# A change to a kernel

A Trainium2 kernel in raw Bass. Each change is traced through the code before it is run; then its result is given, and at the end why.

## The inputs

The reference program's inputs, by name, type and shape:

~~~text
x: float32 [128, 64, 1024]
itok_B_0_7: int32 [128]
itok_B_2182_4065: int32 [128]
itok_B_78_3631: int32 [128]
_lenS: int32 [128]
L0_cond_W_sess: float32 [8, 64, 128]
L0_cond_b_sess: float32 [8, 128]
L0_cond_W2: float32 [128, 64]
L0_cond_b2: float32 [64]
L1_cond_log_dt: float32 [64]
L1_cond_C: float32 [64, 64, 2]
L1_cond_log_A_real: float32 [64, 64]
L1_cond_A_imag: float32 [64, 64]
L1_cond_D: float32 [64]
~~~

## The kernel

This version passes the check below. Parts that the changes do not touch are left out, as marked.

~~~python
import math
from contextlib import ExitStack
import concourse.bass as bass
from concourse import mybir
ALU = mybir.AluOpType
ACT = mybir.ActivationFunctionType
AX_X = mybir.AxisListType.X
F32 = mybir.dt.float32
F16 = mybir.dt.float16
I32 = mybir.dt.int32
P = 128
SCALE = 256.0
UNSCALE = 1.0 / (SCALE * SCALE)
MAGIC = 12582912.0
TWO_PI_PARTS = (6.28125, 0.0019353071795864769)
LN2_PARTS = (0.693359375, -2.12194440054691e-04)
PI_BELOW = 3.1415925
def build_cond_residual(
    nc: bass.Bass,
    x: bass.AP,
    session_ids: bass.AP,
    seq_lens: bass.AP,
# ... lines 23 to 34 left out
):
    B, H, T = x.shape
    S, _, HID = W_sess.shape
    N = A_imag.shape[1]
    assert B == P and HID == P and 2 * H == P and 2 * N == P
    HALF = T // 2
    PAIRS = B // 2
    NB = T // P
    TA = TB = 32
    LOW, HIGH = 4, 8
    TIMES = 2 * (LOW + HIGH)
    assert TA * TB == T and HALF == 512 and LOW * HIGH == TA == TB
    KROW = T + P
    x1_dram = nc.dram_tensor("x1_scratch", (H, B, T), F32).ap()
    k_scratch = nc.dram_tensor("k_halves", (2, H, KROW), F16)
    k_dram = k_scratch.ap()
    NX = 8
    NS = 4
    NT = 4
    AHEAD = 2
    with ExitStack() as ctx:
        def sb(name, shape, dt):
            return ctx.enter_context(nc.sbuf_tensor(name, shape, dt))
        def sem(name):
            return ctx.enter_context(nc.semaphore(name))
        psum = ctx.enter_context(nc.psum_tensor("psum", [P, 8, HALF], F32))
        ident = sb("ident", [P, P], F32)
        iota_t = sb("iota_t", [P, T], F32)
        chan_of_part = sb("chan_of_part", [P, 1], F32)
        part_index = sb("part_index", [P, 1], F32)
# ... lines 65 to 87 left out
        zeros16 = sb("zeros16", [H, P], F16)
# ... lines 89 to 100 left out
        low = sb("low", [P, 4, H, LOW], F32)
        gmat = sb("gmat", [P, H, TA], F32)
        emat = sb("emat", [P, H, TB], F32)
        outer = sb("outer", [P, H, TA], F32)
        is_top = sb("is_top", [P, 1], F32)
        is_bottom = sb("is_bottom", [P, 1], F32)
        k_hi = sb("k_hi", [TA, H, TB], F16)
        k_lo = sb("k_lo", [TA, H, TB], F16)
        d_all = sb("d_all", [TA, H], F32)
        is_last = sb("is_last", [TA, 1], F32)
        d_last = sb("d_last", [TA, H], F32)
        xt = sb("xt", [P, NX, T], F32)
        xs = sb("xs", [P, NS, 2, T], F16)
        hid = sb("hid", [P, 2, 2, T], F32)
        tmp = sb("tmp", [P, T], F32)
        toep = sb("toep", [P, NT, 2, T], F16)
        u_hi = sb("u_hi", [P, 2, NB, P], F16)
        u_lo = sb("u_lo", [P, 2, NB, P], F16)
        ys = sb("ys", [P, 2, T], F32)
        s_ids = sem("s_ids")
        s_par = sem("s_par")
        s_wraw = sem("s_wraw")
        s_small = sem("s_small")
        s_iota = sem("s_iota")
        s_ident0 = sem("s_ident0")
# ... lines 126 to 139 left out
        s_inv = sem("s_inv")
        s_pool = sem("s_pool")
        s_parC = sem("s_parC")
        s_trig = sem("s_trig")
        s_gmat = sem("s_gmat")
        s_kmm = sem("s_kmm")
        s_ksplit = sem("s_ksplit")
        s_kstored = sem("s_kstored")
        x_loaded = [sem(f"x_loaded{n}") for n in range(NX)]
        x1_stored = [sem(f"x1_stored{n}") for n in range(NX)]
        scale_copied = sem("scale_copied")
        hi_by_act = [sem(f"hi_by_act{j}") for j in range(2)]
        hi_by_pool = sem("hi_by_pool")
# ... lines 153 to 161 left out
        u_hi_done = sem("u_hi_done")
        u_split = sem("u_split")
        conv_done = sem("conv_done")
        y_scaled = sem("y_scaled")
        out_ready = sem("out_ready")
        mask_ready = sem("mask_ready")
        act_passed = sem("act_passed")
        pool_passed = sem("pool_passed")
        dve_passed = sem("dve_passed")
        tmp_done = sem("tmp_done")
        def hid_banks(j):
            return psum[:, 2 * j:2 * j + 2, :]
        def mlp_banks(s):
            return psum[:, 4 + 2 * (s % 2):6 + 2 * (s % 2), :]
        def flat(banks):
            return banks.rearrange("p a n -> p (a n)")
        def turn_bank(q):
            return psum[:, q, :]
        def y_banks(h):
            return psum[:, 2 + 2 * (h % 2):4 + 2 * (h % 2), :].rearrange("p a n -> p (a n)")
        mask = psum[:, 6:8, :].rearrange("p a n -> p (a n)")
        small_col = {}
        def sm(name):
            if name not in small_col:
                small_col[name] = len(small_col)
            return small[:, small_col[name], :]
        kpsum = psum[0:TA, 4:8, :].rearrange("p a n -> p (a n)").rearrange("p (h b) -> p h b", b=TB)
        STEPS = PAIRS // NX
        K_STEP = 5
        RECIPROCAL_STEP = 1
        POOL_TURN = 3
        POOL_PAIR = POOL_TURN * NX
        CSTEPS = H // NX
        block = ctx.enter_context(nc.Block())
        @block.sync
        def _(sp):
            for ap, src in ((sid_i, session_ids), (cnt_i, channel_counts), (seq_i, seq_lens)):
                sp.dma_start(ap[:], src.partition_broadcast(P)).then_inc(s_ids, 16)
            sp.dma_start(len_i[:], conv_lens.rearrange("(b a) -> b a", a=1)).then_inc(s_ids, 16)
            for j in range(2):
                sp.dma_start(ws_raw[j * H:(j + 1) * H, :, :], W_sess.rearrange("s c d -> c s d")).then_inc(s_wraw, 16)
            def load_x(p, slot):
                sp.dma_start(xt[:, slot, :], x[bass.ds(2 * p, 2)].rearrange("b c t -> (b c) t")).then_inc(x_loaded[slot], 16)
            def store_x1(p, slot):
                for j in range(2):
                    sp.dma_start(x1_dram[:, bass.ds(2 * p + j, 1), :].rearrange("c b t -> (c b) t"),
                                 xt[j * H:(j + 1) * H, slot, :]).then_inc(x1_stored[slot], 16)
            def stage1_step(i, first, last):
                for s in range(NX):
                    p = i * NX + s
                    sp.wait_ge(x1_ready, p + 1)
                    store_x1(p, s)
                    if not (last and s > 0):
                        nxt = (s + NX - 1) % NX
                        if not (first and s == 0):
                            sp.wait_ge(x1_stored[nxt], 32 * (i + (1 if s > 0 else 0)))
                            load_x(p + NX - 1, nxt)
                    if last and 0 < s <= NT:
                        load_toeplitz(s - 1, s - 1)
            def store_kernel():
                sp.wait_ge(s_zeros, 1)
                sp.wait_ge(s_ksplit, 2)
                for half, src in enumerate((k_hi, k_lo)):
                    sp.dma_start(k_dram[half, :, 0:T].rearrange("h (a b) -> a h b", b=TB), src[:]).then_inc(s_kstored, 16)
                    sp.dma_start(k_dram[half, :, T:KROW], zeros16[:]).then_inc(s_kstored, 16)
            def load_toeplitz(h, slot):
                row = k_dram[:, bass.ds(h, 1), :]
                sp.dma_start(toep[:, slot % NT, :, :], bass.AP(k_scratch, row.offset, [[1, P], [H * KROW, 2], [1, T]])
                             ).then_inc(t_loaded[slot % NT], 16)
            for s in range(NX):
                load_x(s, s)
            stage1_step(0, True, False)
            with sp.Fori(1, K_STEP + 1) as i:
                stage1_step(i, False, False)
            store_kernel()
            with sp.Fori(K_STEP + 1, STEPS - 1) as i:
                stage1_step(i, False, False)
            sp.wait_ge(s_kstored, 64)
            stage1_step(STEPS - 1, False, True)
            def load_channel(h, slot):
                sp.dma_start(xt[:, slot, :], x1_dram[bass.ds(h, 1)].rearrange("a b t -> (a b) t")).then_inc(c_loaded[slot], 16)
            def store_out(h, slot):
                sp.dma_start(out[:, bass.ds(h, 1), :].rearrange("b a t -> (b a) t"), xt[:, slot, :]).then_inc(out_stored[slot], 16)
            def stage2_step(i, first, last):
                for s in range(NX):
                    h = i * NX + s
                    sp.wait_ge(out_ready, h + 1)
                    store_out(h, s)
                    if not (last and s > 0) and not (first and s == 0):
                        nxt = (s + NX - 1) % NX
                        sp.wait_ge(out_stored[nxt], 16 * (i + (1 if s > 0 else 0)))
                        load_channel(h + NX - 1, nxt)
                    if not (last and s + NT >= NX):
                        load_toeplitz(h + NT, s)
# ... lines 256 to 282 left out
            def link(ins):
                done[0] += 1
                ins.then_inc(s_pool, 1)
                pool.wait_ge(s_pool, done[0])
# ... lines 287 to 318 left out
            def over_times(v):
                return (v.unsqueeze(2).to_broadcast([P, H, TIMES]), times[:].unsqueeze(1).to_broadcast([P, H, TIMES]))
# ... lines 321 to 336 left out
            def over_high(dst, high):
                shape = [P, H, HIGH, LOW]
                spread_low = lambda t: t.unsqueeze(2).to_broadcast(shape)
                spread_high = lambda t: t[:, :, high].unsqueeze(3).to_broadcast(shape)
                split = lambda t: t.rearrange("p h (x y) -> p h x y", y=LOW)
                mul(split(dst), spread_low(u), spread_high(tab_c))
                link(mul(split(outer[:]), spread_low(v), spread_high(tab_im)))
                return add(dst, dst, outer[:])
# ... lines 345 to 391 left out
            def copy_scales(i):
                nc.gpsimd.tensor_copy(scale_now[:], channel_scale[:, bass.ds(i * NX, NX)]).then_inc(scale_copied, 1)
            def split_hi(i, s):
                p = i * NX + s
                pool.wait_ge(x_loaded[s], 16 * (i + 1))
                pool.wait_ge(h_ready, 2 * (p - NS) + 2)
                if s == 0:
                    pool.wait_ge(scale_copied, i - POOL_TURN + 1)
                pool.sem_inc(pool_passed, 1)
                nc.gpsimd.tensor_scalar(xs[H:P, s % NS, 1, :], xt[H:P, s, :], scale_now[H:P, s:s + 1], 1.0,
                                        ALU.mult, ALU.mult).then_inc(hi_by_pool, 1)
            def step(i, first):
                if not first:
                    pool.wait_ge(hi_by_pool, NX * i - POOL_PAIR)
                copy_scales(i)
                for s in range(NX):
                    split_hi(i, s)
# ... lines 409 to 412 left out
        def _(act):
            act.dma_start(bs_sb[:], b_sess).then_inc(s_small, 16)
            for ap, src in ((par[:, 0:N], log_A_real), (par[:, N:2 * N], A_imag),
                            (par[:, 2 * N:4 * N], C.rearrange("h n z -> h (n z)")), (ex[:, 0, :], log_dt.partition_broadcast(P))):
                act.dma_start(ap, src).then_inc(s_par, 16)
            act.dma_start(w2_sb[:], W2).then_inc(s_small, 16)
            for j in range(2):
                act.dma_start(b2_col[j * H:(j + 1) * H, :], b2.rearrange("(s a) -> s a", a=1)).then_inc(s_small, 16)
            act.dma_start(d_all[:], D.partition_broadcast(TA)).then_inc(s_small, 16)
            def split_hi(i, s, j, first):
                p = i * NX + s
                q = slice(j * H, (j + 1) * H)
                act.wait_ge(x_loaded[s], 16 * (i + 1))
                if not (first and s < NS):
                    act.wait_ge(h_ready, 2 * (p - NS) + 2)
                act.sem_inc(act_passed, 1)
                nc.scalar.activation(xs[q, s % NS, j, :], xt[q, s, :], ACT.Copy,
                                     scale=channel_scale[q, bass.ds(p, 1)]).then_inc(hi_by_act[j], 1)
            def step(i, first, last):
                for s in range(NX):
                    p = i * NX + s
                    for j in range(2):
                        act.wait_ge(h_ready, 2 * p + j + 1)
                        if j == 0 and not (first and s < 2):
                            act.wait_ge(o_ready, p - 1)
                        act.sem_inc(act_passed, 1)
                        nc.scalar.activation(hid[:, s % 2, j, :], flat(hid_banks(j)), ACT.Gelu,
                                             bias=bias_all[:, bass.ds(2 * p + j, 1)],
                                             scale=UNSCALE).then_inc(gelu_done, 1)
                        over, slot = divmod(s + AHEAD + 1, NX)
                        static = isinstance(i, int)
                        if not (last and over) and (j == 0 or static and p + AHEAD + 1 < POOL_PAIR):
                            split_hi(i + over, slot, j, first and not over)
# ... lines 446 to 448 left out
            for s in range(AHEAD + 1):
                for j in range(2):
                    split_hi(0, s, j, True)
            act.wait_ge(s_bias, 1)
            step(0, True, False)
            act.wait_ge(s_re, 1)
            nc.scalar.activation(sm("t_step"), sm("re"), ACT.Tanh, scale=0.5).then_inc(s_trig, 1)
            act.wait_ge(s_tables, 1)
            nc.scalar.activation(tab_re[:], tab_re[:], ACT.Exp).then_inc(s_trig, 1)
            one = LOW - 2
            nc.scalar.activation(sm("sin_half"), tab_im[:, :, one], ACT.Sin, scale=0.5).then_inc(s_trig, 1)
            nc.scalar.activation(sm("sin"), tab_im[:, :, one], ACT.Sin).then_inc(s_trig, 1)
            nc.scalar.activation(tab_c[:], tab_im[:], ACT.Sin, scale=0.5).then_inc(s_trig, 1)
            act.wait_ge(s_trig, 5)
            nc.scalar.activation(tab_im[:], tab_im[:], ACT.Sin).then_inc(s_trig, 1)
            for i in range(1, POOL_TURN):
                step(i, False, False)
            with act.Fori(POOL_TURN, STEPS - 1) as i:
                step(i, False, False)
            step(STEPS - 1, False, True)
            def split_hi(i, s, first):
                h = i * NX + s
                for q in range(2):
                    act.wait_ge(turned, 2 * h + q + 1)
                    if q == 0 and not (first and s < 2):
                        act.wait_ge(conv_done, h - 1)
                    nc.scalar.activation(u_hi[:, s % 2, q * (NB // 2):(q + 1) * (NB // 2), :].rearrange("p k b -> p (k b)"),
                                         turn_bank(q), ACT.Copy, scale=SCALE).then_inc(u_hi_done, 1)
            def unscale(h, s, first):
                act.wait_ge(conv_done, h + 1)
                if not (first and s < 2):
                    act.wait_ge(out_ready, h - 1)
                y = y_banks(s)
                nc.scalar.activation(ys[:, s % 2, :], bass.AP(y.tensor, y.offset + T - 1, [y.ap[0], [-1, T]]), ACT.Copy, scale=UNSCALE).then_inc(y_scaled, 1)
            def step2(i, first, last):
                for s in range(NX):
                    if s < NX - 1:
                        split_hi(i, s + 1, first)
                    elif not last:
                        split_hi(i + 1, 0, False)
                    unscale(i * NX + s, s, first)
            split_hi(0, 0, True)
            step2(0, True, False)
            with act.Fori(1, CSTEPS - 1) as i:
                step2(i, False, False)
            step2(CSTEPS - 1, False, True)
        @block.vector
        def _(dve):
            chain = [0]
            def link(ins):
                chain[0] += 1
                ins.then_inc(s_chain, 1)
                dve.wait_ge(s_chain, chain[0])
            V = nc.vector
            V.memset(zeros16[:], 0.0).then_inc(s_zeros, 1)
            dve.wait_ge(s_par, 64)
            c_parts = par[:, 2 * N:4 * N].rearrange("h (n z) -> h n z", z=2)
            for k, v in enumerate((par[:, 0:N], par[:, N:2 * N], c_parts[:, :, 0], c_parts[:, :, 1])):
                ins = V.tensor_copy(par2[:, k], v.unsqueeze(1).to_broadcast([H, 2, N]))
            ins.then_inc(s_par2, 1)
            dve.wait_ge(s_iota, 6)
            V.tensor_scalar(is_bottom[:], part_index[:], float(N), None, ALU.is_ge)
            V.tensor_scalar(is_top[:], part_index[:], float(N), None, ALU.is_lt)
            V.tensor_scalar(is_last[:], part_index[0:TA, :], float(TA - 1), None, ALU.is_equal)
            dve.wait_ge(s_parT, 1)
            V.tensor_copy(parT[:], psum[:, 6, 0:4 * H].rearrange("p (k h) -> p k h", k=4)).then_inc(s_parC, 1)
            dve.wait_ge(s_ids, 64)
            V.tensor_copy(chan_of_part[0:H, :], part_index[0:H, :])
            V.tensor_scalar(chan_of_part[H:P, :], part_index[H:P, :], float(-H), None, ALU.add)
            V.tensor_copy(sid_f[:], sid_i[:])
# ... lines 519 to 525 left out
            link(V.tensor_copy(seq_min_i[:], seq_min[:, 0:1]))
            V.tensor_scalar(onehot[:], sid_f[0:S, :], part_index[0:S, 0:1], None, ALU.is_equal).then_inc(s_onehot, 1)
            V.tensor_scalar(w_offset_f[:], sid_f[0:1, :], float(S - 1), 0.0, ALU.min, ALU.max)
            link(V.tensor_scalar(live[:], cnt_f[:], chan_of_part[:, 0:1], SCALE, ALU.is_gt, ALU.mult))
            V.tensor_scalar(w_offset[:], w_offset_f[:], 2.0 * HID, None, ALU.mult).then_inc(s_offset, 1)
            for j in range(2):
                q = slice(j * H, (j + 1) * H)
                ins = V.tensor_copy(channel_scale[q, :], live[q, :].rearrange("p (n j) -> p n j", j=2)[:, :, j])
            ins.then_inc(s_scale, 1)
            dve.wait_ge(s_wraw, 32)
            link(V.tensor_scalar(w_tab[:, :, 0, :], ws_raw[:], SCALE, None, ALU.mult))
            V.scalar_tensor_tensor(out=w_tab[:, :, 1, :], in0=ws_raw[:], scalar=SCALE, in1=w_tab[:, :, 0, :],
                                   op0=ALU.mult, op1=ALU.subtract).then_inc(s_wsplit, 1)
            dve.wait_ge(s_biasmm, 1)
            V.tensor_copy(bias_all[:], psum[:, 7, 0:B]).then_inc(s_bias, 1)
            def reciprocals():
                dve.wait_ge(s_abs2, 1)
                dve.wait_ge(s_trig, 1)
                link(V.tensor_scalar(sm("one_minus_t"), sm("t_step"), -1.0, 1.0, ALU.mult, ALU.add))
                V.reciprocal(sm("inv"), sm("abs2"))
                V.reciprocal(sm("inv_t"), sm("one_minus_t")).then_inc(s_inv, 1)
            def split_kernel():
                dve.wait_ge(s_small, 80)
                link(V.tensor_scalar(d_last[:], d_all[:], 1.0, is_last[:, 0:1], ALU.add, ALU.mult))
                dve.wait_ge(s_kmm, 1)
                link(V.tensor_tensor(kpsum[:, :, TB - 1], kpsum[:, :, TB - 1], d_last[:], ALU.add))
                V.tensor_scalar(k_hi[:], kpsum, SCALE, None, ALU.mult).then_inc(s_ksplit, 1)
                dve.wait_ge(s_ksplit, 1)
                V.scalar_tensor_tensor(out=k_lo[:].rearrange("p h b -> p (h b)"), in0=kpsum.rearrange("p h b -> p (h b)"),
                                       scalar=SCALE, in1=k_hi[:].rearrange("p h b -> p (h b)"),
                                       op0=ALU.mult, op1=ALU.subtract).then_inc(s_ksplit, 1)
            def split_lo(i, s, by_pool):
                p = i * NX + s
                for j in range(2):
                    q = slice(j * H, (j + 1) * H)
                    other = slice((1 - j) * H, (2 - j) * H)
                    if j == 1 and by_pool:
                        dve.wait_ge(hi_by_pool, p - POOL_PAIR + 1)
                    else:
                        dve.wait_ge(hi_by_act[j], p + 1)
                    V.scalar_tensor_tensor(out=xs[other, s % NS, j, :], in0=xt[q, s, :],
                                           scalar=channel_scale[q, bass.ds(p, 1)],
                                           in1=xs[q, s % NS, j, :], op0=ALU.mult, op1=ALU.subtract).then_inc(x_split, 1)
            def add_mlp(i, s, masked):
                p = i * NX + s
                dve.wait_ge(o_ready, p + 1)
                if not masked:
                    V.scalar_tensor_tensor(out=xt[:, s, :], in0=flat(mlp_banks(s)), scalar=b2_col[:, 0:1],
# ... lines 574 to 580 left out
                V.scalar_tensor_tensor(out=tmp[:], in0=iota_t[:], scalar=seq_pair[:, bass.ds(p, 1)],
                                       in1=tmp[:], op0=ALU.is_lt, op1=ALU.mult).then_inc(tmp_done, 1)
                dve.wait_ge(tmp_done, 2 * p + 2)
                V.tensor_tensor(xt[:, s, :], xt[:, s, :], tmp[:], ALU.add).then_inc(x1_ready, 1)
            def step(i, last, masked):
                for s in range(NX):
                    over, slot = divmod(s + AHEAD, NX)
                    if not (last and over):
                        split_lo(i + over, slot, not isinstance(i, int) or i + over >= POOL_TURN)
                    add_mlp(i, s, masked)
            def stage1(masked):
                for s in range(AHEAD):
                    split_lo(0, s, False)
                for i in range(RECIPROCAL_STEP):
                    step(i, False, masked)
                reciprocals()
                for i in range(RECIPROCAL_STEP, K_STEP):
                    step(i, False, masked)
                split_kernel()
                with dve.Fori(K_STEP, STEPS - 1) as i:
                    step(i, False, masked)
                step(STEPS - 1, True, masked)
            shortest = dve.value_load(seq_min_i[0:1, 0:1])
            before = chain[0]
            with dve.If(shortest < T):
                stage1(True)
            chain[0] = before
            with dve.Else():
                stage1(False)
            dve.wait_ge(x1_ready, PAIRS)
            V.tensor_scalar(mask, iota_t[:], len_f[:, 0:1], None, ALU.is_lt).then_inc(mask_ready, 1)
            dve.wait_ge(mask_ready, 1)
            def split_u(i, s):
                h = i * NX + s
                for q in range(2):
                    blocks = slice(q * (NB // 2), (q + 1) * (NB // 2))
                    dve.wait_ge(u_hi_done, 2 * h + q + 1)
                    V.scalar_tensor_tensor(out=u_lo[:, s % 2, blocks, :].rearrange("p k b -> p (k b)"),
                                           in0=turn_bank(q), scalar=SCALE,
                                           in1=u_hi[:, s % 2, blocks, :].rearrange("p k b -> p (k b)"),
                                           op0=ALU.mult, op1=ALU.subtract).then_inc(u_split, 1)
            def finish(h, s):
                dve.wait_ge(y_scaled, h + 1)
                dve.sem_inc(dve_passed, 1)
                V.copy_predicated(xt[:, s, :], mask.bitcast(I32), ys[:, s % 2, :]).then_inc(out_ready, 1)
            def step2(i, last):
                for s in range(NX):
                    if s < NX - 1:
                        split_u(i, s + 1)
                    elif not last:
                        split_u(i + 1, 0)
                    finish(i * NX + s, s)
            split_u(0, 0)
            with dve.Fori(0, CSTEPS - 1) as i:
                step2(i, False)
            step2(CSTEPS - 1, True)
        @block.tensor
        def _(pe):
            M = nc.tensor.matmul
            pe.wait_ge(s_par2, 1)
            pe.wait_ge(s_ident, 1)
            for k in range(4):
                ins = nc.tensor.transpose(psum[:, 6, k * H:(k + 1) * H], par2[:, k].rearrange("h a n -> h (a n)"),
                                          ident[0:H, 0:H])
            ins.then_inc(s_parT, 1)
            pe.wait_ge(s_small, 80)
            pe.wait_ge(s_onehot, 1)
            M(psum[:, 7, 0:B], bs_sb[:], onehot[:], start=True, stop=True).then_inc(s_biasmm, 1)
            w_flat = w_tab[:].rearrange("p s h d -> p (s h d)")
            def offsets(i):
                _, values = nc.values_load_multi_w_load_instructions(
                    w_offset[0:1, bass.ds(i * 2 * NX, 2 * NX)], engines=[mybir.EngineType.PE],
                    min_val=0, max_val=(S - 1) * 2 * HID,
                    skip_runtime_bounds_check_because="w_offset is clamped to the table where it is made")
                return values
            def hidden(i, s, j, first, at):
                p = i * NX + s
                pe.wait_ge(x_split, 2 * p + j + 1)
                if not (first and s == 0):
                    pe.wait_ge(gelu_done, 2 * (p - 1) + j + 1)
                for bank in range(2):
                    cols = slice(bank * HALF, (bank + 1) * HALF)
                    for half in range(2):
                        ins = M(hid_banks(j)[:, bank, :], w_flat[:, bass.ds(at[2 * s + j] + half * HID, HID)],
                                xs[:, s % NS, j, cols], start=(half == 0), stop=(half == 1))
                ins.then_inc(h_ready, 1)
            def output(p, s, first):
                pe.wait_ge(gelu_done, 2 * p + 2)
                if not first:
                    pe.wait_ge(x1_ready, p - 1)
                for bank in range(2):
                    for j in range(2):
                        ins = M(mlp_banks(s)[j * H:(j + 1) * H, bank, :], w2_sb[:],
                                hid[:, s % 2, j, bank * HALF:(bank + 1) * HALF], start=True, stop=True)
                ins.then_inc(o_ready, 1)
            def step(i, first, behind_kernel):
                at = offsets(i)
                for s in range(NX):
                    for j in range(2):
                        hidden(i, s, j, first, at)
                    if s == 1 and behind_kernel:
                        pe.wait_ge(s_ksplit, 2)
                    if not (s == 0 and (first or behind_kernel)):
                        output(i * NX + s - 1, (s - 1) % NX, first and s < 3)
            pe.wait_ge(s_offset, 1)
            pe.wait_ge(s_wsplit, 1)
            step(0, True, False)
            with pe.Fori(1, K_STEP) as i:
                step(i, False, False)
            output(K_STEP * NX - 1, NX - 1, False)
            pe.wait_ge(s_gmat, 1)
            pe.wait_ge(x1_ready, K_STEP * NX)
            for h in range(H):
                ins = M(kpsum[:, h, :], gmat[:, h, :], emat[:, h, :], start=True, stop=True)
            ins.then_inc(s_kmm, 1)
            step(K_STEP, False, True)
            with pe.Fori(K_STEP + 1, STEPS) as i:
                step(i, False, False)
            output(PAIRS - 1, NX - 1, False)
            def turn(i, s, first):
                h = i * NX + s
                pe.wait_ge(c_loaded[s], 16 * (i + 1))
                for q in range(2):
                    if not (first and s == 0):
                        pe.wait_ge(u_split, 2 * (h - 1) + q + 1)
                    for b in range(NB // 2):
                        k = q * (NB // 2) + b
                        ins = nc.tensor.transpose(turn_bank(q)[:, b * P:(b + 1) * P], xt[:, s, k * P:(k + 1) * P], ident[:])
                    ins.then_inc(turned, 1)
            def conv(i, s, first):
                h = i * NX + s
                pe.wait_ge(t_loaded[s % NT], 16 * (i * (NX // NT) + s // NT + 1))
                pe.wait_ge(u_split, 2 * h + 2)
                if not (first and s < 2):
                    pe.wait_ge(y_scaled, h - 1)
                y = y_banks(s)
                for k in range(NB):
                    for u, half in ((u_hi, 0), (u_hi, 1), (u_lo, 0)):
                        for bank in range(2):
                            begin, end = bank * HALF, min(T - k * P, (bank + 1) * HALF)
                            if begin >= end:
                                continue
                            ins = M(y[:, begin:end], u[:, s % 2, k, :], toep[:, s % NT, half, k * P + begin:k * P + end],
                                    start=(k == 0 and u is u_hi and half == 0),
                                    stop=(k == NB - 1 - bank * NB // 2 and u is u_lo))
                ins.then_inc(conv_done, 1)
            def step2(i, first, last):
                for s in range(NX):
                    if s < NX - 1:
                        turn(i, s + 1, first)
                    elif not last:
                        turn(i + 1, 0, False)
                    conv(i, s, first)
            pe.wait_ge(x1_ready, PAIRS)
            pe.wait_ge(mask_ready, 1)
            turn(0, 0, True)
            step2(0, True, False)
            with pe.Fori(1, CSTEPS - 1) as i:
                step2(i, False, False)
            step2(CSTEPS - 1, False, True)
_INS = ['x', 'itok_B_0_7', 'itok_B_2182_4065', 'itok_B_78_3631', '_lenS', 'L0_cond_W_sess', 'L0_cond_b_sess',
        'L0_cond_W2', 'L0_cond_b2', 'L1_cond_log_dt', 'L1_cond_C', 'L1_cond_log_A_real', 'L1_cond_A_imag', 'L1_cond_D']
_OUTS = [((128, 64, 1024), 'float32')]
def kernel(**inputs):
# ... lines 745 to 750 left out
    for name in _INS:
        a = _np.ascontiguousarray(inputs[name])
        arrays[f"in_{name}_dram"] = a
        args.append(nc.dram_tensor(f"in_{name}_dram", a.shape, _mybir.dt.from_np(a.dtype), kind="ExternalInput").ap())
    for i, (shape, dtype) in enumerate(_OUTS):
        dt = _mybir.dt.from_np(_np.dtype(dtype))
        args.append(nc.dram_tensor(f"out_{i}_dram", shape, dt, kind="ExternalOutput").ap())
# ... lines 758 to 762 left out
~~~

## The check

Each version is built for the chip and then run in the instruction-level simulator with its race detector on. The run must end, and the outputs must be finite and agree with the reference within bounds. A version can fail by a data race, a semaphore race, a deadlock, NaN or inf, wrong values, a read of memory that it has not written, or a refusal by the build. The simulator fills memory that was never written with NaN and refuses most reads of bytes that still belong to an earlier tile. The race detector takes semaphore waits and drains, with what follows from them, as order. Queue order serves between TensorE's matmuls and transposes, except in the row-tile case below; on another engine it does not order a compute instruction's write after an earlier compute instruction's read, whatever the distance. It also counts as data races, when nothing orders them, two engines on one PSUM bank and 32-partition quadrant, reads included; two matmuls from different row tiles of one tiling mode into one bank and quadrant; and two Pool instructions in which different Q7 cores both read or both write the same 16 partitions, the cores being counted from each operand's start partition. A wait on an engine's compute instruction covers its earlier compute instructions. Most reads of SBUF or PSUM bytes last written under another tensor's name are refused, padding included.

## Change 1, to the kernel above

~~~diff
--- before.py
+++ after.py
@@ -44,10 +44,14 @@
     LOW, HIGH = 4, 8
     TIMES = 2 * (LOW + HIGH)
     assert TA * TB == T and HALF == 512 and LOW * HIGH == TA == TB
-    KROW = T + P
+    Q = T // 4
+    K_COLS = T - Q
+    TW = 2 * K_COLS
+    KROW = TW + P
     x1_dram = nc.dram_tensor("x1_scratch", (H, B, T), F32).ap()
+    k_dram = nc.dram_tensor("k_bounce", (H, T), F32).ap()
     k_scratch = nc.dram_tensor("k_halves", (2, H, KROW), F16)
-    k_dram = k_scratch.ap()
+    halves_dram = k_scratch.ap()
     NX = 8
     NS = 4
     NT = 4
@@ -104,19 +108,23 @@
         outer = sb("outer", [P, H, TA], F32)
         is_top = sb("is_top", [P, 1], F32)
         is_bottom = sb("is_bottom", [P, 1], F32)
-        k_hi = sb("k_hi", [TA, H, TB], F16)
-        k_lo = sb("k_lo", [TA, H, TB], F16)
-        d_all = sb("d_all", [TA, H], F32)
-        is_last = sb("is_last", [TA, 1], F32)
-        d_last = sb("d_last", [TA, H], F32)
+        k_raw = sb("k_raw", [TA, H, TB], F32)
+        k_early = sb("k_early", [H, K_COLS], F32)
+        k_rows = sb("k_rows", [H, 2, K_COLS], F32)
+        k_hi = sb("k_hi", [H, 2, K_COLS], F16)
+        k_lo = sb("k_lo", [H, 2, K_COLS], F16)
+        d_col = sb("d_col", [H, 1], F32)
         xt = sb("xt", [P, NX, T], F32)
         xs = sb("xs", [P, NS, 2, T], F16)
         hid = sb("hid", [P, 2, 2, T], F32)
         tmp = sb("tmp", [P, T], F32)
-        toep = sb("toep", [P, NT, 2, T], F16)
-        u_hi = sb("u_hi", [P, 2, NB, P], F16)
-        u_lo = sb("u_lo", [P, 2, NB, P], F16)
-        ys = sb("ys", [P, 2, T], F32)
+        toep = sb("toep", [P, NT, 2, TW], F16)
+        u_hi = xs[:, 0, :, :].rearrange("p s (k b) -> p s k b", b=P)
+        u_lo = xs[:, 1, :, :].rearrange("p s (k b) -> p s k b", b=P)
+        v_hi = xs[:, 2, :, 0:Q]
+        v_lo = xs[:, 3, :, 0:Q]
+        v32 = hid[:, 1, :, 0:Q]
+        ys = hid[:, 0, :, :]
         s_ids = sem("s_ids")
         s_par = sem("s_par")
         s_wraw = sem("s_wraw")
@@ -143,6 +151,9 @@
         s_trig = sem("s_trig")
         s_gmat = sem("s_gmat")
         s_kmm = sem("s_kmm")
+        s_kraw = sem("s_kraw")
+        s_kbounce = sem("s_kbounce")
+        s_krow = sem("s_krow")
         s_ksplit = sem("s_ksplit")
         s_kstored = sem("s_kstored")
         x_loaded = [sem(f"x_loaded{n}") for n in range(NX)]
@@ -165,6 +176,11 @@
         y_scaled = sem("y_scaled")
         out_ready = sem("out_ready")
         mask_ready = sem("mask_ready")
+        u1_copied = sem("u1_copied")
+        v_made = sem("v_made")
+        v_hi_done = sem("v_hi_done")
+        v_split = sem("v_split")
+        combined = sem("combined")
         act_passed = sem("act_passed")
         pool_passed = sem("pool_passed")
         dve_passed = sem("dve_passed")
@@ -179,7 +195,9 @@
             return psum[:, q, :]
         def y_banks(h):
             return psum[:, 2 + 2 * (h % 2):4 + 2 * (h % 2), :].rearrange("p a n -> p (a n)")
-        mask = psum[:, 6:8, :].rearrange("p a n -> p (a n)")
+        def v_bank(h):
+            return psum[:, 6 + h % 2, 0:Q]
+        mask = iota_t[:]
         small_col = {}
         def sm(name):
             if name not in small_col:
@@ -187,9 +205,10 @@
             return small[:, small_col[name], :]
         kpsum = psum[0:TA, 4:8, :].rearrange("p a n -> p (a n)").rearrange("p (h b) -> p h b", b=TB)
         STEPS = PAIRS // NX
-        K_STEP = 5
+        K_STEP = 4
         RECIPROCAL_STEP = 1
         POOL_TURN = 3
+        SPLIT_STEP = 5
         POOL_PAIR = POOL_TURN * NX
         CSTEPS = H // NX
         block = ctx.enter_context(nc.Block())
@@ -206,8 +225,10 @@
                 for j in range(2):
                     sp.dma_start(x1_dram[:, bass.ds(2 * p + j, 1), :].rearrange("c b t -> (c b) t"),
                                  xt[j * H:(j + 1) * H, slot, :]).then_inc(x1_stored[slot], 16)
-            def stage1_step(i, first, last):
+            def stage1_step(i, first, last, midway=None):
                 for s in range(NX):
+                    if midway and s == NX // 2:
+                        midway()
                     p = i * NX + s
                     sp.wait_ge(x1_ready, p + 1)
                     store_x1(p, s)
@@ -218,23 +239,32 @@
                             load_x(p + NX - 1, nxt)
                     if last and 0 < s <= NT:
                         load_toeplitz(s - 1, s - 1)
+            def turn_kernel():
+                sp.wait_ge(s_kraw, 1)
+                sp.dma_start(k_dram.rearrange("h (a b) -> a h b", b=TB), k_raw[:]).then_inc(s_kbounce, 16)
+                sp.wait_ge(s_kbounce, 16)
+                sp.dma_start(k_early[:], k_dram[:, 0:K_COLS]).then_inc(s_krow, 16)
+                sp.dma_start(k_rows[:, 1, :], k_dram[:, Q:T]).then_inc(s_krow, 16)
             def store_kernel():
                 sp.wait_ge(s_zeros, 1)
                 sp.wait_ge(s_ksplit, 2)
                 for half, src in enumerate((k_hi, k_lo)):
-                    sp.dma_start(k_dram[half, :, 0:T].rearrange("h (a b) -> a h b", b=TB), src[:]).then_inc(s_kstored, 16)
-                    sp.dma_start(k_dram[half, :, T:KROW], zeros16[:]).then_inc(s_kstored, 16)
+                    sp.dma_start(halves_dram[half, :, 0:TW], src[:].rearrange("h a n -> h (a n)")).then_inc(s_kstored, 16)
+                    sp.dma_start(halves_dram[half, :, TW:KROW], zeros16[:]).then_inc(s_kstored, 16)
             def load_toeplitz(h, slot):
-                row = k_dram[:, bass.ds(h, 1), :]
-                sp.dma_start(toep[:, slot % NT, :, :], bass.AP(k_scratch, row.offset, [[1, P], [H * KROW, 2], [1, T]])
+                row = halves_dram[:, bass.ds(h, 1), :]
+                sp.dma_start(toep[:, slot % NT, :, :], bass.AP(k_scratch, row.offset, [[1, P], [H * KROW, 2], [1, TW]])
                              ).then_inc(t_loaded[slot % NT], 16)
             for s in range(NX):
                 load_x(s, s)
             stage1_step(0, True, False)
-            with sp.Fori(1, K_STEP + 1) as i:
+            with sp.Fori(1, K_STEP) as i:
+                stage1_step(i, False, False)
+            stage1_step(K_STEP, False, False, midway=turn_kernel)
+            for i in range(K_STEP + 1, SPLIT_STEP + 1):
                 stage1_step(i, False, False)
             store_kernel()
-            with sp.Fori(K_STEP + 1, STEPS - 1) as i:
+            for i in range(SPLIT_STEP + 1, STEPS - 1):
                 stage1_step(i, False, False)
             sp.wait_ge(s_kstored, 64)
             stage1_step(STEPS - 1, False, True)
@@ -418,7 +448,7 @@
             act.dma_start(w2_sb[:], W2).then_inc(s_small, 16)
             for j in range(2):
                 act.dma_start(b2_col[j * H:(j + 1) * H, :], b2.rearrange("(s a) -> s a", a=1)).then_inc(s_small, 16)
-            act.dma_start(d_all[:], D.partition_broadcast(TA)).then_inc(s_small, 16)
+            act.dma_start(d_col[:], D.rearrange("(s a) -> s a", a=1)).then_inc(s_small, 16)
             def split_hi(i, s, j, first):
                 p = i * NX + s
                 q = slice(j * H, (j + 1) * H)
@@ -463,7 +493,11 @@
             nc.scalar.activation(tab_im[:], tab_im[:], ACT.Sin).then_inc(s_trig, 1)
             for i in range(1, POOL_TURN):
                 step(i, False, False)
-            with act.Fori(POOL_TURN, STEPS - 1) as i:
+            for i in range(POOL_TURN, K_STEP):
+                step(i, False, False)
+            act.wait_ge(s_kmm, 1)
+            nc.scalar.activation(k_raw[:], kpsum, ACT.Copy).then_inc(s_kraw, 1)
+            with act.Fori(K_STEP, STEPS - 1) as i:
                 step(i, False, False)
             step(STEPS - 1, False, True)
             def split_hi(i, s, first):
@@ -474,20 +508,25 @@
                         act.wait_ge(conv_done, h - 1)
                     nc.scalar.activation(u_hi[:, s % 2, q * (NB // 2):(q + 1) * (NB // 2), :].rearrange("p k b -> p (k b)"),
                                          turn_bank(q), ACT.Copy, scale=SCALE).then_inc(u_hi_done, 1)
+                    if q == 0:
+                        nc.scalar.activation(v32[:, s % 2, :], turn_bank(0)[:, Q:2 * Q], ACT.Copy).then_inc(u1_copied, 1)
+                act.wait_ge(v_made, h + 1)
+                nc.scalar.activation(v_hi[:, s % 2, :], v32[:, s % 2, :], ACT.Copy, scale=SCALE).then_inc(v_hi_done, 1)
             def unscale(h, s, first):
                 act.wait_ge(conv_done, h + 1)
                 if not (first and s < 2):
                     act.wait_ge(out_ready, h - 1)
                 y = y_banks(s)
-                nc.scalar.activation(ys[:, s % 2, :], bass.AP(y.tensor, y.offset + T - 1, [y.ap[0], [-1, T]]), ACT.Copy, scale=UNSCALE).then_inc(y_scaled, 1)
+                nc.scalar.activation(ys[:, s % 2, :], bass.AP(y.tensor, y.offset + T - 1, [y.ap[0], [-1, T]]), ACT.Copy,
+                                     scale=UNSCALE).then_inc(y_scaled, 1)
             def step2(i, first, last):
                 for s in range(NX):
-                    if s < NX - 1:
-                        split_hi(i, s + 1, first)
-                    elif not last:
-                        split_hi(i + 1, 0, False)
+                    over, slot = divmod(s + 2, NX)
+                    if not (last and over):
+                        split_hi(i + over, slot, first and not over)
                     unscale(i * NX + s, s, first)
             split_hi(0, 0, True)
+            split_hi(0, 1, True)
             step2(0, True, False)
             with act.Fori(1, CSTEPS - 1) as i:
                 step2(i, False, False)
@@ -509,7 +548,6 @@
             dve.wait_ge(s_iota, 6)
             V.tensor_scalar(is_bottom[:], part_index[:], float(N), None, ALU.is_ge)
             V.tensor_scalar(is_top[:], part_index[:], float(N), None, ALU.is_lt)
-            V.tensor_scalar(is_last[:], part_index[0:TA, :], float(TA - 1), None, ALU.is_equal)
             dve.wait_ge(s_parT, 1)
             V.tensor_copy(parT[:], psum[:, 6, 0:4 * H].rearrange("p (k h) -> p k h", k=4)).then_inc(s_parC, 1)
             dve.wait_ge(s_ids, 64)
@@ -546,13 +584,15 @@
                 V.reciprocal(sm("inv_t"), sm("one_minus_t")).then_inc(s_inv, 1)
             def split_kernel():
                 dve.wait_ge(s_small, 80)
-                link(V.tensor_scalar(d_last[:], d_all[:], 1.0, is_last[:, 0:1], ALU.add, ALU.mult))
-                dve.wait_ge(s_kmm, 1)
-                link(V.tensor_tensor(kpsum[:, :, TB - 1], kpsum[:, :, TB - 1], d_last[:], ALU.add))
-                V.tensor_scalar(k_hi[:], kpsum, SCALE, None, ALU.mult).then_inc(s_ksplit, 1)
+                dve.wait_ge(s_krow, 32)
+                last = k_rows[:, 1, K_COLS - 1:K_COLS]
+                link(V.tensor_tensor(k_rows[:, 0, :], k_rows[:, 1, :], k_early[:], ALU.add))
+                link(V.scalar_tensor_tensor(out=last, in0=d_col[:], scalar=1.0, in1=last, op0=ALU.add, op1=ALU.add))
+                rows = k_rows[:].rearrange("h a n -> h (a n)")
+                V.tensor_scalar(k_hi[:].rearrange("h a n -> h (a n)"), rows, SCALE, None, ALU.mult).then_inc(s_ksplit, 1)
                 dve.wait_ge(s_ksplit, 1)
-                V.scalar_tensor_tensor(out=k_lo[:].rearrange("p h b -> p (h b)"), in0=kpsum.rearrange("p h b -> p (h b)"),
-                                       scalar=SCALE, in1=k_hi[:].rearrange("p h b -> p (h b)"),
+                V.scalar_tensor_tensor(out=k_lo[:].rearrange("h a n -> h (a n)"), in0=rows, scalar=SCALE,
+                                       in1=k_hi[:].rearrange("h a n -> h (a n)"),
                                        op0=ALU.mult, op1=ALU.subtract).then_inc(s_ksplit, 1)
             def split_lo(i, s, by_pool):
                 p = i * NX + s
@@ -594,10 +634,10 @@
                 for i in range(RECIPROCAL_STEP):
                     step(i, False, masked)
                 reciprocals()
-                for i in range(RECIPROCAL_STEP, K_STEP):
+                for i in range(RECIPROCAL_STEP, SPLIT_STEP):
                     step(i, False, masked)
                 split_kernel()
-                with dve.Fori(K_STEP, STEPS - 1) as i:
+                with dve.Fori(SPLIT_STEP, STEPS - 1) as i:
                     step(i, False, masked)
                 step(STEPS - 1, True, masked)
             shortest = dve.value_load(seq_min_i[0:1, 0:1])
@@ -619,18 +659,33 @@
                                            in0=turn_bank(q), scalar=SCALE,
                                            in1=u_hi[:, s % 2, blocks, :].rearrange("p k b -> p (k b)"),
                                            op0=ALU.mult, op1=ALU.subtract).then_inc(u_split, 1)
+                    if q == 0:
+                        dve.wait_ge(u1_copied, h + 1)
+                        V.tensor_tensor(v32[:, s % 2, :], turn_bank(0)[:, 0:Q], v32[:, s % 2, :],
+                                        ALU.subtract).then_inc(v_made, 1)
+                dve.wait_ge(v_hi_done, h + 1)
+                V.scalar_tensor_tensor(out=v_lo[:, s % 2, :], in0=v32[:, s % 2, :], scalar=SCALE, in1=v_hi[:, s % 2, :],
+                                       op0=ALU.mult, op1=ALU.subtract).then_inc(v_split, 1)
             def finish(h, s):
                 dve.wait_ge(y_scaled, h + 1)
+                dve.sem_inc(dve_passed, 1)
+                v = v_bank(s)
+                backwards = bass.AP(v.tensor, v.offset + Q - 1, [v.ap[0], [-1, Q]])
+                third, last = (ys[:, s % 2, n * Q:(n + 1) * Q] for n in (2, 3))
+                V.scalar_tensor_tensor(out=third, in0=backwards, scalar=UNSCALE, in1=third, op0=ALU.mult, op1=ALU.add)
+                V.scalar_tensor_tensor(out=last, in0=backwards, scalar=-UNSCALE, in1=last,
+                                       op0=ALU.mult, op1=ALU.add).then_inc(combined, 1)
+                dve.wait_ge(combined, h + 1)
                 dve.sem_inc(dve_passed, 1)
                 V.copy_predicated(xt[:, s, :], mask.bitcast(I32), ys[:, s % 2, :]).then_inc(out_ready, 1)
             def step2(i, last):
                 for s in range(NX):
-                    if s < NX - 1:
-                        split_u(i, s + 1)
-                    elif not last:
-                        split_u(i + 1, 0)
+                    over, slot = divmod(s + 2, NX)
+                    if not (last and over):
+                        split_u(i + over, slot)
                     finish(i * NX + s, s)
             split_u(0, 0)
+            split_u(0, 1)
             with dve.Fori(0, CSTEPS - 1) as i:
                 step2(i, False)
             step2(CSTEPS - 1, True)
@@ -679,7 +734,7 @@
                     for j in range(2):
                         hidden(i, s, j, first, at)
                     if s == 1 and behind_kernel:
-                        pe.wait_ge(s_ksplit, 2)
+                        pe.wait_ge(s_kraw, 1)
                     if not (s == 0 and (first or behind_kernel)):
                         output(i * NX + s - 1, (s - 1) % NX, first and s < 3)
             pe.wait_ge(s_offset, 1)
@@ -702,7 +757,10 @@
                 pe.wait_ge(c_loaded[s], 16 * (i + 1))
                 for q in range(2):
                     if not (first and s == 0):
-                        pe.wait_ge(u_split, 2 * (h - 1) + q + 1)
+                        if q == 0:
+                            pe.wait_ge(v_made, h)
+                        else:
+                            pe.wait_ge(u_split, 2 * h)
                     for b in range(NB // 2):
                         k = q * (NB // 2) + b
                         ins = nc.tensor.transpose(turn_bank(q)[:, b * P:(b + 1) * P], xt[:, s, k * P:(k + 1) * P], ident[:])
@@ -712,17 +770,30 @@
                 pe.wait_ge(t_loaded[s % NT], 16 * (i * (NX // NT) + s // NT + 1))
                 pe.wait_ge(u_split, 2 * h + 2)
                 if not (first and s < 2):
-                    pe.wait_ge(y_scaled, h - 1)
+                    pe.wait_ge(combined, h - 1)
                 y = y_banks(s)
-                for k in range(NB):
-                    for u, half in ((u_hi, 0), (u_hi, 1), (u_lo, 0)):
-                        for bank in range(2):
-                            begin, end = bank * HALF, min(T - k * P, (bank + 1) * HALF)
-                            if begin >= end:
-                                continue
-                            ins = M(y[:, begin:end], u[:, s % 2, k, :], toep[:, s % NT, half, k * P + begin:k * P + end],
-                                    start=(k == 0 and u is u_hi and half == 0),
-                                    stop=(k == NB - 1 - bank * NB // 2 and u is u_lo))
+                half_blocks = NB // 2
+                own = lambda half, begin, end: toep[:, s % NT, half, K_COLS + begin - Q:K_COLS + end - Q]
+                summed = lambda half, begin, end: toep[:, s % NT, half, begin - Q:end - Q]
+                def products(out_cols, stationary, table, begin, start, stop):
+                    width = out_cols.shape[-1]
+                    for n, (u, half) in enumerate(((0, 0), (0, 1), (1, 0))):
+                        ins = M(out_cols, stationary[u], table(half, begin, begin + width),
+                                start=start and n == 0, stop=stop and n == 2)
+                    return ins
+                for k in (half_blocks, 0, 1, 2, 3, 5, 6, 7):
+                    u = (u_hi[:, s % 2, k, :], u_lo[:, s % 2, k, :])
+                    r = k % half_blocks
+                    at = 0 if k >= half_blocks else HALF
+                    products(y[:, at:at + HALF - r * P], u, own, HALF + r * P, r == 0, r == half_blocks - 1)
+                    if k < half_blocks // 2:
+                        products(y[:, 0:Q], u, summed, Q + k * P, False, False)
+                    elif k < half_blocks:
+                        products(y[:, Q:2 * Q], u, summed, Q + k * P, False, False)
+                pe.wait_ge(v_split, h + 1)
+                for m in range(Q // P):
+                    v = tuple(t[:, s % 2, m * P:(m + 1) * P] for t in (v_hi, v_lo))
+                    ins = products(v_bank(s), v, own, Q + m * P, m == 0, m == Q // P - 1)
                 ins.then_inc(conv_done, 1)
             def step2(i, first, last):
                 for s in range(NX):
@@ -732,7 +803,6 @@
                         turn(i + 1, 0, False)
                     conv(i, s, first)
             pe.wait_ge(x1_ready, PAIRS)
-            pe.wait_ge(mask_ready, 1)
             turn(0, 0, True)
             step2(0, True, False)
             with pe.Fori(1, CSTEPS - 1) as i:
~~~

### Trace

1. Hunks in order.
- Q=256, K_COLS=768, TW=1536, KROW=1664; new DRAM `k_bounce`; `k_scratch` rows widen.
- SBUF: `k_raw`, `k_early`, `k_rows`, `d_col` new; `k_hi`/`k_lo` become [64,2,768]; `toep` widens; `u_hi`, `u_lo`, `v_hi`, `v_lo` become views of `xs`; `v32`, `ys` views of `hid`.
- New semaphores `s_kraw`, `s_kbounce`, `s_krow`, `u1_copied`, `v_made`, `v_hi_done`, `v_split`, `combined`.
- `v_bank` is bank 6 or 7; `mask` moves from PSUM to `iota_t`; K_STEP 4, SPLIT_STEP 5.
- Sync: `midway`, `turn_kernel`, wider store and Toeplitz load, loops regrouped.
- Act: `d_col` load; `kpsum` copied to `k_raw`; `v32` copy and `v_hi`; `step2` runs two channels ahead.
- Vector: `split_kernel` reads `k_rows`; `v32` subtract, `v_lo`; `finish` adds `v_bank`; two channels ahead.
- PE: waits `s_kraw`; `turn` waits `v_made`/`u_split`; `conv` rewritten and waits `combined`, `v_split`; the `mask_ready` wait is dropped.

2. Space, bytes per partition. `toep` grows from 16384 to 24576 (+8192). Added: `k_raw` 8192, `k_early` 3072, `k_rows` 6144, `d_col` 4. `k_hi` and `k_lo` fall from 4096 to 3072 each (−2048). Removed: `u_hi`, `u_lo` 8192, `ys` 8192, `d_all`, `d_last`, `is_last` 516. Net about +6.5 KiB. Lines 65 to 100 are left out, so the total cannot be formed.

3. The `kpsum` copy: can Act block PE? PE runs `output(31)`, needing `gelu_done >= 64`, which Act gives in step 3, before `act.wait_ge(s_kmm, 1)`. `x1_ready >= 32` needs Vector's step 3, whose `split_lo` for pairs 32 and 33 waits on `hi_by_act[0]` up to 34; Act's step 3 issues `split_hi` through pair 34. The k matmuls therefore run and `s_kraw` rises. PE's next write to banks 4 to 7 is `output(32)` at s=1, behind `pe.wait_ge(s_kraw, 1)`. Vector's `add_mlp(32)` follows `o_ready >= 33`. The banks are ordered.

4. The bounce. `turn_kernel` runs at i=4, s=4, after `x1_ready >= 36`, so `s_kraw` is already 1. `sp.wait_ge(s_kbounce, 16)` separates the DRAM write from both reads, and `dve.wait_ge(s_krow, 32)` takes both loads in full. `k_rows[:, 0, :]` is written by the linked add before `rows` is read. Vector reaches `split_kernel` after step 4 (`x1_ready` 40); Sync's midway needs only 36. `store_kernel` follows Sync's step 5, and the loads Vector's step 5 needs come from Sync's steps 4 and 5. No cycle forms. The Toeplitz read ends at 127+1535=1662 < 1664.

5. `mask` in `iota_t`: `V.tensor_scalar(mask, iota_t[:], ...)` is in place, after `dve.wait_ge(x1_ready, PAIRS)`, which covers the earlier reads in `add_mlp`. PE's first `v_bank` write follows `pe.wait_ge(x1_ready, PAIRS)`. The removal is covered.

6. Aliases. Act's first `u_hi` write waits `turned >= 1`, which follows PE's `x1_ready >= 64` wait and so all stage-one uses of `xs` and `hid`. `v32` is `hid[:, 1]`, `ys` is `hid[:, 0]`: disjoint. The views keep the names `xs` and `hid`.

7. Stage-two order per engine.
- PE: turn0, turn1, conv0, turn2, conv1, turn3, conv2.
- Act: hi0, hi1, hi2, unscale0, hi3, unscale1.
- Vector: u0, u1, u2, finish0, u3, finish1.
turn2 waits `v_made >= 2`, `u_split >= 4` (u1). hi2 waits `turned >= 5` and `conv_done >= 1`; conv0 precedes turn2 on PE and needs, beside its Toeplitz load, only u0. conv1 (first, s<2) skips `combined`. turn3 needs u2, which needs hi2. conv2 waits `combined >= 1`: finish0 follows u2 and unscale0. Middle: conv(h) needs finish(h−2), after u(h), after hi(h), after turn(h) and conv(h−2), all earlier on PE. unscale(h) waits `out_ready >= h−1`, finish(h−2), after u(h); fine. `c_loaded` for channel h+7 follows `out_ready >= h+1`, well ahead. Last trip: s=6, 7 skip the split on both engines. No deadlock.

8. `v32` reuse. Act writes slot h%2 for channel h after `turned >= 2h+1`; turn(h) q=1... the q=0 wait is `v_made >= h`, from u(h−1), which follows u(h−2)'s `v_lo` read on Vector; a wait on an engine's compute instruction covers its earlier compute instructions. `v_hi` and `v_lo` overwrite follows `conv_done >= h−1`. `v_bank(s)` is rewritten after `combined >= h−1`. These close.

9. Bank 0 in the q=0 half. Act issues, for channel 0:
`activation(u_hi[...], turn_bank(q), ACT.Copy, scale=SCALE).then_inc(u_hi_done, 1)`, then at once
`activation(v32[:, s % 2, :], turn_bank(0)[:, Q:2 * Q], ACT.Copy).then_inc(u1_copied, 1)`.
Vector issues `dve.wait_ge(u_hi_done, 2 * h + q + 1)`, value 1 for h=0, q=0, then `scalar_tensor_tensor(out=u_lo[...], in0=turn_bank(q), ...)`, a read of all 512 columns of bank 0 on 128 partitions. Is that read ordered against Act's second read of bank 0? `u_hi_done >= 1` covers the `u_hi` activation and what precedes it, not the `v32` copy, which comes later. `dve.wait_ge(u1_copied, h + 1)` stands only after the `u_lo` instruction. In the other direction Act has no wait between its two activations, so nothing puts the copy after `u_split`. Both reads start when the `u_hi` activation ends. The Trainium skill, "PSUM — Partial Sum Buffer", states that a ScalarE read with a VectorE read on one bank and quadrant collides, on disjoint columns too, and the check counts that pair as a data race. In the passing code Act read each turn bank once, before `u_hi_done`. The added copy leaves the pair unordered for h=0 and every later channel.

10. Remaining places. For q=1, Act reads bank 1 before `u_hi_done` 2 and Vector after it; the `v32` subtract reads bank 0 after `u1_copied`. In `conv`, k=4 starts bank 2 over columns 0:512, k=0 starts bank 3, so each bank has one `start`, and the `summed` products add onto written columns; k=7 and k=3 stop. Table indices: `own` from 768+256−256=768 to 768+1024−256=1536; `summed` for k=3 spans 384:640. All lie within TW. In `finish`, `third` and `last` are disjoint, each instruction has one PSUM input, and `combined` orders both before `copy_predicated`. `add_mlp` and `kernel` are partly left out.

11. Weighing. The build shows no illegal operand; space cannot be settled from the printed lines, and growth is modest. Stage one is ordered and free of cycles. The first fault met is step 9: Act's `v32` copy and Vector's `u_lo` instruction read bank 0 with no semaphore between them, on every schedule, from channel 0. Numerical errors in the new convolution would show only at the end. The forecast is a data race by PSUM bank conflict.

Verdict before the run: it fails with a data race (chance of passing: 6 in 100).

### Result

The version failed with a data race.

~~~text
PsumBankConflict: PSUM bank conflict (core 0): DVE READ(psum) and the earlier Activation READ(psum) both use PSUM bank 0, partitions 0-31, and nothing orders them: the earlier instruction is Activation instruction #235 and engine DVE is only synchronized with Activation instructions through #234.
Prior Instruction I-1893 : ACT Activation out=[dt.float32@hid_set+2048:[[4096, 128], [1, 256]]] in=[dt.float32@psum_set+256:[[4096, 128], [1, 256]], 0, 1, 0] func=ActivationFunctionType.Copy  update:S[u1_copied]++1
Current Instruction I-3649 : DVE TensorScalarPtr wait:S[u_hi_done]>=1 out=[dt.float16@xs_set+2048:[[8192, 128], [1, 512]]] in=[dt.float32@psum_set:[[4096, 128], [1, 512]], 256, dt.float16@xs_set:[[8192, 128], [1, 512]]] op0=AluOpType.mult reverse0=False op1=AluOpType.subtract reverse1=False apply_transpose=False is_tensor_scalar_addr=False is_scalar_tensor_tensor=True is_tensor_tensor_scan=False negate_second_output=False  update:S[u_split]++1
~~~

## Trying a fix

Step 9 found this fault. Activation #235 is the `v32` copy, which raises `u1_copied`; the DVE instruction waits only for `u_hi_done` >= 1, which reaches #234. Both read bank 0, so Vector needs the `u1_copied` wait before its `u_lo` instruction for q=0, not after it.

~~~diff
--- before.py
+++ after.py
@@ -656,4 +656,6 @@
                     blocks = slice(q * (NB // 2), (q + 1) * (NB // 2))
                     dve.wait_ge(u_hi_done, 2 * h + q + 1)
+                    if q == 0:
+                        dve.wait_ge(u1_copied, h + 1)
                     V.scalar_tensor_tensor(out=u_lo[:, s % 2, blocks, :].rearrange("p k b -> p (k b)"),
                                            in0=turn_bank(q), scalar=SCALE,
@@ -661,5 +663,4 @@
                                            op0=ALU.mult, op1=ALU.subtract).then_inc(u_split, 1)
                     if q == 0:
-                        dve.wait_ge(u1_copied, h + 1)
                         V.tensor_tensor(v32[:, s % 2, :], turn_bank(0)[:, 0:Q], v32[:, s % 2, :],
                                         ALU.subtract).then_inc(v_made, 1)
~~~

Both of Act's bank 0 reads now end before Vector's first read, and the subtract stays behind the same wait. Act issues the copy without needing Vector's current channel, so no cycle forms. Bank 1 has one Act read, before `u_hi_done`. No space is added. The recounted products give the same convolution. The remaining risk is a later fault in the new second stage that this one hid, or one in left-out lines. Chance of passing: 88 in 100.

The patched version passed the check.

The run confirms that the moved wait closes the conflict and that no later fault shows in the simulator; the patched version was not run on a chip. The patch cures the fault. It gives up only the overlap of the two bank 0 reads. For q=0 the kept `u_hi_done` wait is now redundant, since `u1_copied` covers it. A wait on `u_split` before Act's copy would be another place to mend.

## Why change 1 failed

Two engines must not use one PSUM bank and 32-partition quadrant at once, two reads included; the check counts this, and the Trainium skill, "PSUM — Partial Sum Buffer", gives the rule. Before the change, the increment that Vector awaited sat on Act's only read of the bank.

A chip would be harmed when the reads overlap (not run): that page states that such a pair raises a collision error and colliding readers mostly get wrong data.

The trace in hindsight. Step 9 decided it and holds. Step 2 left space open because declarations are left out; the version built and ran, so the net growth of 6656 bytes per partition fits. Step 11 left the convolution's values open; the patched version differs only in the waits of `split_u` and passes, which settles for the simulator the values, the bounce of step 4 and the absence of deadlock argued in steps 3 and 7. Step 10 named the gap left by the partly printed `add_mlp`, on which steps 3, 5 and 6 partly rested; the passing run showed no fault there.

To carry over. When a change adds a second read of a PSUM bank after the instruction that raises a semaphore, check every other engine that waits on that semaphore before it reads or writes the same bank and quadrant: the added read must be ordered against that access, in one direction or the other, by a wait or by what follows from other waits, even where both accesses only read.
